# A change to a kernel

A Trainium2 kernel in raw Bass. Each change is traced through the code before it is run; then its result is given, and at the end why.

## The inputs

From the reference program:

~~~python
kernel_name = 'mk_seq_preln_d1_jaxref_r4_1ec1fd'
~~~

The reference program's inputs, by name, type and shape:

~~~text
L0_attn_u: float32 [2, 4096, 256]
L0_attn_W_in: float32 [4640, 256]
L0_attn_conv_w: float32 [4352, 4]
L0_attn_conv_b: float32 [4352]
L0_attn_z_bias: float32 [256]
L0_attn_D: float32 [32]
L0_attn_W_out: float32 [256, 256]
L0_ffn_weight: float32 [256, 256]
L0_ffn_bias: float32 [256]
L0_ffn_delta_w: float32 [256, 8]
L0_ffn_delta_act: float32 [1]
~~~

## The kernel

This version passes the check below. Parts that the changes do not touch are left out, as marked.

~~~python
from contextlib import ExitStack
import concourse.bass as bass
from concourse import mybir
ALU = mybir.AluOpType
ACT = mybir.ActivationFunctionType
F32, F16, BF16, I32 = mybir.dt.float32, mybir.dt.float16, mybir.dt.bfloat16, mybir.dt.int32
AX = mybir.AxisListType
P = 128
D = 256
KT = D // P
NH = 32
HD = D // NH
NS = 64
T = 512
Q = 64
NC = T // Q
NSUB = T // P
NP = NH // 2
HALO = 4
HT = T // 2
# ... lines 21 to 33 left out
W_X, W_Z = NP, NP + 1
# ... lines 35 to 37 left out
class Steps:
    def __init__(self, sem, names, lead=0):
        self.sem, self.names, self.lead = sem, names.split(), lead
    def after(self, name, turn):
        return (turn + self.lead) * len(self.names) + self.names.index(name) + 1
    def turns(self, n):
        return (n + self.lead) * len(self.names)
class Dmas:
    def __init__(self, sem):
        self.sem = sem
    def done(self, n):
        return n * 16 + 16
def build(nc, u, w_in, conv_w, conv_b, z_bias, d_skip, w_out, f_w, f_b, f_dw, f_da, constf, constb, out):
    NB, L, _ = u.shape
    BPB = L // T
    NBLK = NB * BPB
# ... lines 54 to 56 left out
    with ExitStack() as ctx:
        def sb(name, shape, dt=F32):
            return ctx.enter_context(nc.sbuf_tensor(name, shape, dt))
        def sem(name):
            return ctx.enter_context(nc.semaphore(name))
        cs_d = nc.dram_tensor("cs_d", [NBLK, NH, 3, T], BF16).ap()
        ecs_d = nc.dram_tensor("ecs_d", [NBLK, NH, T], F32).ap()
        yd_d = nc.dram_tensor("yd_d", [NBLK, D, T], F32).ap()
        yo_d = nc.dram_tensor("yo_d", [NBLK, NP, P, P], F32).ap()
        CF = sb("CF", [P, constf.shape[1]])
# ... lines 67 to 69 left out
        MK4 = sb("MK4", [P, NP, NSUB])
# ... lines 71 to 73 left out
        WALL = sb("WALL", [P, NP + 2, 2, KT, 2, P], F16)
        WA = sb("WA", [P, KT, 2, P], F16)
        PAR = sb("PAR", [P, NP + 1, 2, 5])
        UNDO = sb("UNDO", [P, 40])
        ZB = sb("ZB", [P, 2])
        DSK = sb("DSK", [P, 2])
        WOT = sb("WOT", [P, 2, D])
        WQT = sb("WQT", [P, KT, 3, D], BF16)
        FBP = sb("FBP", [3, D], BF16)
# ... lines 83 to 89 stand in the diff
        GZ = [sb(f"GZ{e}", [P, 2, T]) for e in range(2)]
        ZS = sb("ZS", [P, 2, T])
        XD = sb("XD", [P, NSUB, NH * 32])
        XW = sb("XW", [P, NSUB, NH * 32])
        WDT = [sb(f"WDT{e}", [P, NSUB, NH]) for e in range(2)]
        AB = sb("AB", [P, 10, P])
        CSP = sb("CSP", [P, 3, P], BF16)
        DM = sb("DM", [P, NP, NSUB, 2])
        D0 = sb("D0", [P, NP, 2 * HD, CS])
        SCR = sb("SCR", [P, NP, 2 * HD, CS])
        BTK = sb("BTK", [P, NSUB, P])
# ... lines 101 to 103 left out
        RS = [sb(f"RS{e}", [KD, NC, Q], BF16) for e in range(2)]
        RM = [sb(f"RM{e}", [KD, NC, 2 * Q], BF16) for e in range(2)]
        YDO = sb("YDO", [P, 4, 2, HT])
# ... lines 107 to 113 stand in the diff
        XQ = sb("XQ", [P, 2 * D], BF16)
        XQT = sb("XQT", [P, 2 * KT, P], BF16)
        POW = sb("POW", [P, NSUB])
# ... lines 117 to 120 left out
        UC = EU[:, 2 * T:4 * T].rearrange("p (s d) -> p s d", s=NSUB)
        XR = [XRB[:, 0, :], XRB[:, 1, :]]
        WRB = [YDO[:, :, :, :].rearrange("p a b t -> p (a b t)").rearrange("p (n d) -> p n d", d=D),
               EU[:, :].rearrange("p (n d) -> p n d", d=D)]
        CWR = sb("CWR", [P, NP + 1, 2, 5])
# ... lines 126 to 131 left out
        FB = GZ[1][0:1, 0, 0:D]
        FBS = sb("FBS", [1, 3, D], BF16)
# ... lines 134 to 152 left out
        w_dve = Steps(sem("w_dve"), "max floor expo scale undo par")
        w_act = Steps(sem("w_act"), "scaled")
        t_pe = Steps(sem("t_pe"), "t")
        t_act = Steps(sem("t_act"), "high", lead=2)
        t_dve = Steps(sem("t_dve"), "low", lead=2)
        o_dve = Steps(sem("o_dve"), "wout amax floor expo inv step inv2 xs clip bits clamp up q wq wq2 wq3 "
                                    "p1 r1 p2 r2 p3")
# ... lines 160 to 167 stand in the diff
        a_pool = Steps(sem("a_pool"), "xw0 xw gz", lead=1)
        h_pe = Steps(sem("h_pe"), "xt d0", lead=1)
        h_act = Steps(sem("h_act"), "xd d0", lead=1)
        h_pool = Steps(sem("h_pool"), "xw0 xw xs", lead=1)
        f_pe = Steps(sem("f_pe"), "b c", lead=3)
        f_act = Steps(sem("f_act"), "b3 b2 c3 c2", lead=3)
        f_dve = Steps(sem("f_dve"), "b0 b1 c0 c1", lead=3)
        f_pool = Steps(sem("f_pool"), "b c", lead=3)
        b_pe = Steps(sem("b_pe"), "t s n d", lead=2)
        b_act = Steps(sem("b_act"), "btk lm", lead=2)
        b_dve = Steps(sem("b_dve"), "carry scan", lead=2)
# ... lines 179 to 190 stand in the diff
        def at(i):
            return bass.ds(i, 1)
        def conv_turn(b, v, last):
# ... lines 194 to 198 left out
        def run_blocks(engine, body):
            body(0, 0, c=False, tail=False)
            body(1, 1, tail=False)
            if UNROLLED:
                for b in range(2, NBLK - 2):
                    body(b, b % 2)
            else:
                with engine.Fori(0, (NBLK - 4) // 2) as k:
                    for p in range(2):
                        body(k * 2 + 2 + p, p)
            body(NBLK - 2, 0, ln=False)
            body(NBLK - 1, 1, a=False, ln=False)
        @blk.sync
        def _(sync):
            for dmas in (*st_out, st_cs, *st_y):
                sync.sem_inc(dmas.sem, dmas.done(0))
            def load_u(b):
                sync.wait_ge(a_pe.sem, a_pe.after("ut1", b - 1))
                sync.dma_start(LNU[:, :, :], u_v[b]).then_inc(ld_u, 16)
            def load_weights(c):
                if c >= 2:
                    sync.wait_ge(t_pe.sem, t_pe.after("t", 3 if c == 2 else 4 * c - 6))
                dst = WRB[c % 2]
                if c == 0:
                    sync.dma_start(dst[:, 0:2, :], w_in[0:D].rearrange("(t p) d -> p t d", p=P)).then_inc(ld_w[0], 16)
                    sync.dma_start(dst[:, 2:4, :], w_in[CH_Z:CH_Z + D].rearrange("(t p) d -> p t d", p=P)
                                   ).then_inc(ld_w[0], 16)
                    for s in range(NSUB):
                        sync.dma_start(dst[s * NH:(s + 1) * NH, 4, :], w_in[CH_A:CH_A + NH]).then_inc(ld_w[0], 16)
# ... lines 228 to 265 left out
            def store_y(b, j, g):
                e = j % 2
                sync.wait_ge(y_act.sem, y_act.after("ysb", g))
# ... lines 269 to 272 left out
            def store_sums(b):
# ... lines 274 to 278 left out
                sync.dma_start(ecs_d[b].rearrange("h (s t) -> s h t", s=NSUB), AB[:, 6, :]).then_inc(st_cs.sem, 16)
            def load_c(b):
# ... lines 281 to 286 left out
                for half in range(2):
                    cols = slice(half * HT, (half + 1) * HT)
                    for ct in range(2):
                        pairs = yo_d[b].rearrange("j (s r) t -> s j r t", s=NSUB)[:, ct * (NP // 2):(ct + 1) * (NP // 2)]
                        for s in range(2):
                            sync.dma_start(YO[half][:, ct, s * P:(s + 1) * P],
                                           pairs[half * 2 + s, :, 0:16, :]).then_inc(ld_y, 16)
                    sync.dma_start(YD[half], yd_d[b].rearrange("(c p) t -> p c t", p=P)[:, :, cols]).then_inc(ld_y, 16)
                sync.wait_ge(c_dve.sem, c_dve.after("res1", b - 1))
                sync.dma_start(UC, u_v[b]).then_inc(ld_uc, 16)
            def store_c(b, half):
                sync.wait_ge(c_dve.sem, c_dve.after(f"out{half}", b))
                sync.dma_start(out_v[b][half], XR[half].rearrange("p (s d) -> p s d", s=2)).then_inc(st_out[half].sem, 16)
# ... lines 300 to 319 left out
            sync.dma_start(LNU[:, :, :], u_v[0]).then_inc(ld_u, 16)
# ... lines 321 to 361 left out
            for half in range(2):
                sync.wait_ge(st_out[half].sem, st_out[half].done(NBLK))
# ... lines 364 to 370 left out
        def _(dve):
# ... lines 372 to 377 left out
            for steps in (t_dve, a_dve, b_dve, m_dve, c_dve):
                dve.sem_inc(steps.sem, steps.turns(0))
# ... lines 380 to 382 left out
            def l_stats(b, tiles):
                for s in tiles:
                    i = v_.bn_stats(STA[:, s, :], LNU[:, s, :])
                if NSUB - 1 in tiles:
                    i.then_inc(l_dve.sem, 1)
            def l_begin(b):
                dve.wait_ge(ld_u, b * 16 + 16)
            def l_sums(b):
                dve.wait_ge(l_dve.sem, l_dve.after("stats", b))
                for s in range(NSUB):
                    i = v_.bn_aggr(MVA[:, s, :], STA[:, s, :])
# ... lines 394 to 405 stand in the diff
                    dve.wait_ge(w_dve.sem, w_dve.after(name, c))
                amax, rs = WS[:, 0, 0:n], WS[:, 1, 0:n]
# ... lines 408 to 414 left out
                v_.tensor_scalar(rs.bitcast(I32), amax.bitcast(I32), -1.0, float((254 + W_EXP) << 23),
                                 ALU.mult, ALU.add).then_inc(w_dve.sem, 1)
# ... lines 417 to 420 left out
                if c == 0:
                    src, dst, back = CWR[:, W_X], PAR[:, W_X], undo[:, 0:2]
                else:
                    pairs = slice(c * 4 - 4, c * 4)
                    src = CWR[:, pairs].rearrange("p n t k -> p (n t) k")
                    dst = PAR[:, pairs].rearrange("p n t k -> p (n t) k")
# ... lines 427 to 431 left out
            def w_low(i):
                bank = ps[2][:, i % 2, :]
                dve.wait_ge(t_act.sem, t_act.after("high", i))
                if i == 2:
                    v_.tensor_tensor(WA[:, :, 1, :], bank[:, 0:D].rearrange("p (k m) -> p k m", k=KT), WA[:, :, 0, :],
                                     ALU.subtract).then_inc(t_dve.sem, 1)
                else:
                    dst = WALL[:, (W_X, W_Z, None, *range(NP))[i]]
                    v_.tensor_tensor(dst[:, :, :, 1, :], bank.rearrange("p (t k m) -> p t k m", t=2, k=KT),
                                     dst[:, :, :, 0, :], ALU.subtract).then_inc(t_dve.sem, 1)
            def conv_first(tv, tile, pair, dst):
                name = "bc"[tile]
                src = (psB, psC)[tile]
# ... lines 445 to 449 left out
                v_.scalar_tensor_tensor(t, tap(src, 1), par[:, 1:2], t, ALU.mult, ALU.add).then_inc(f_dve.sem, 1)
            def scan(b, j, g):
                if j == 0:
                    dve.wait_ge(a_act.sem, a_act.after("d0", b))
                if j == NP // 2:
                    dve.wait_ge(h_act.sem, h_act.after("d0", b))
                dve.wait_ge(b_pe.sem, b_pe.after("n", g))
                v_.tensor_tensor_scan(SCR[:, j].rearrange("n a c -> n (a c)"), D0[:, j].rearrange("n a c -> n (a c)"),
                                      psN, 0.0, ALU.mult, ALU.add).then_inc(b_dve.sem, 1)
# ... lines 459 to 462 left out
            def masked(g):
                dve.wait_ge(b_pe.sem, b_pe.after("s", g))
                dve.wait_ge(b_act.sem, b_act.after("lm", g))
                v_.tensor_tensor(halves(MM[:, :]), psS, halves(LM[:, :]), ALU.mult).then_inc(m_dve.sem, 1)
            def a_low(b, p, i):
                dve.wait_ge(a_pe.sem, a_pe.after(f"ut{i}", b))
                dve.wait_ge(a_act.sem, a_act.after(f"uh{i}", b))
                cols = slice(HALO + i * HT, HALO + (i + 1) * HT)
                v_.scalar_tensor_tensor(UT[p][:, :, 1, cols], split(psG, HT), U_SCALE, UT[p][:, :, 0, cols],
                                        ALU.mult, ALU.subtract).then_inc(a_dve.sem, 1)
            def a_halo(b, p):
                v_.tensor_scalar(UT[p][:, :, :, 0:HALO], UT[1 - p][:, :, :, T:T + HALO], keep[:, at(b * NP)], None,
                                 ALU.mult).then_inc(a_dve.sem, 1)
# ... lines 476 to 480 left out
            def a_relu(b):
                dve.wait_ge(a_act.sem, a_act.after("abs", b))
                v_.tensor_scalar(AB[:, 0, :], psG[:, 0:P], UNDO[:, 4:5], 0.0, ALU.mult, ALU.max).then_inc(a_dve.sem, 1)
            def a_sums(b):
                then = a_then(b)
                dve.wait_ge(a_act.sem, a_act.after("ln", b))
# ... lines 487 to 500 left out
            def a_chunks(b):
# ... lines 502 to 504 left out
                v_.tensor_tensor(DM[:, :, :, :].rearrange("h j s c -> h (j s) c"), ends,
                                 MK4[:, :, :].rearrange("h j s -> h (j s)").unsqueeze(2).broadcast_to([P, NP * NSUB, 2]),
                                 ALU.mult).then_inc(a_dve.sem, 1)
            def c_then(b):
                def then(ins, name):
                    ins.then_inc(c_dve.sem, 1)
                    dve.wait_ge(c_dve.sem, c_dve.after(name, b))
                return then
            def c_res(b, i):
# ... lines 514 to 516 left out
                v_.tensor_tensor(XR[i], psG, UC[:, 2 * i:2 * i + 2, :].rearrange("p s d -> p (s d)"), ALU.add
                                 ).then_inc(c_dve.sem, 1)
            def c_stats(b, i):
                dve.wait_ge(c_dve.sem, c_dve.after(f"res{i}", b))
                for s in range(2):
                    k = v_.bn_stats(STC[:, i, s, :], XR[i][:, s * D:(s + 1) * D])
                k.then_inc(c_dve.sem, 1)
            def c_sums(b, i):
                dve.wait_ge(c_dve.sem, c_dve.after(f"stats{i}", b))
                for s in range(2):
                    k = v_.bn_aggr(MVC[:, i, s, :], STC[:, i, s, :])
                k.then_inc(c_dve.sem, 1)
                dve.wait_ge(c_dve.sem, c_dve.after(f"aggr{i}", b))
                v_.tensor_scalar(VEC[:, i, :], MVC[:, i, :, 1], EPS, None, ALU.add).then_inc(c_dve.sem, 1)
            q_e, q_inv, q_step = QE[:, 0, :], QE[:, 1, :], QE[:, 2, :]
            def exponents(then, x, src):
                then(v_.tensor_reduce(q_e, split(src), AX.X, ALU.max, apply_absolute_value=True), "amax" + x)
                then(v_.tensor_scalar(q_e, q_e, TINY, None, ALU.max), "floor" + x)
                then(v_.tensor_scalar(q_e.bitcast(I32), q_e.bitcast(I32), EXPONENT, None, ALU.bitwise_and), "expo" + x)
                then(v_.tensor_scalar(q_inv.bitcast(I32), q_e.bitcast(I32), -1.0, float(256 << 23), ALU.mult, ALU.add),
# ... lines 537 to 539 left out
            def clipped(then, x):
                then(v_.tensor_scalar(QX[:, :], QX[:, :], 6.0, -6.0, ALU.min, ALU.max), "clip" + x)
            def round_bits(then, x):
                then(v_.tensor_scalar(QM[:, :].bitcast(I32), QX[:, :].bitcast(I32), EXPONENT, None, ALU.bitwise_and),
                     "bits" + x)
            def round_clamp(then, x):
                then(v_.tensor_scalar(QM[:, :], QM[:, :], 1.0, 4.0, ALU.max, ALU.min), "clamp" + x)
            def round_up(then, x):
# ... lines 548 to 561 stand in the diff
                                                  q_inv.unsqueeze(2).broadcast_to([P, 2 * NQB, QB]),
                                                  ALU.mult, ALU.mult), f"xs{i}")
                clipped(c_then(b), str(i))
            def c_quantised(b, i):
                dve.wait_ge(c_dve.sem, c_dve.after(f"q{i}", b))
# ... lines 567 to 570 left out
                v_.tensor_tensor(split(XQ[:, :]), split(QX[:, :]),
                                 q_step.unsqueeze(2).broadcast_to([P, 2 * NQB, QB]), ALU.mult).then_inc(c_dve.sem, 1)
            def c_out(b, i):
                dve.wait_ge(c_pe.sem, c_pe.after(f"ffn{i}", b))
                v_.tensor_tensor(XR[i], psG, XR[i], ALU.add).then_inc(c_dve.sem, 1)
# ... lines 576 to 578 left out
            def o_scale():
                dve.wait_ge(o_pe.sem, o_pe.after("wout", 0))
                o_then(v_.tensor_copy(WOT[:, :, :], split(psG, D)), "wout")
# ... lines 582 to 615 left out
            def body(b, p, a=True, c=True, tail=True, ln=True):
                g0 = b * NP
                for v in range(SLOTS):
# ... lines 619 to 680 left out
                    if v == 6 and ln:
                        l_begin(b + 2)
                        l_stats(b + 2, (0, 1))
                    if v == 7 and ln:
# ... lines 685 to 702 stand in the diff
                        o_round()
                    if v == 16 and not c:
                        o_parts()
            l_begin(0)
# ... lines 707 to 714 stand in the diff
            a_low(0, 0, 0)
            a_low(0, 0, 1)
            v_.memset(UT[0][:, :, :, 0:HALO], 0.0).then_inc(a_dve.sem, 1)
# ... lines 718 to 729 left out
            l_begin(1)
            l_stats(1, range(NSUB))
            l_sums(1)
# ... lines 733 to 740 stand in the diff
            bias_parts()
            carry(0, 0)
            run_blocks(dve, body)
            scan(NBLK - 1, NP - 1, NG - 1)
            masked(NG - 1)
            c_scale(NBLK - 2, 1)
            round_bits(c_then(NBLK - 2), "1")
            round_clamp(c_then(NBLK - 2), "1")
            round_up(c_then(NBLK - 2), "1")
            round_down(c_then(NBLK - 2), "1")
            c_quantised(NBLK - 2, 1)
            c_out(NBLK - 2, 1)
            t = NBLK - 1
            c_res(t, 0)
# ... lines 755 to 761 stand in the diff
            round_clamp(c_then(t), "0")
            round_up(c_then(t), "0")
# ... lines 764 to 770 stand in the diff
            round_clamp(c_then(t), "1")
            round_up(c_then(t), "1")
# ... lines 773 to 776 left out
        def _(pool):
            g_ = nc.gpsimd
            g_.memset(XW[:], 0.0)
            g_.memset(POW[:], -0.5).then_inc(zeroed, 1)
            for steps in (a_pool, h_pool, c_pool):
                pool.sem_inc(steps.sem, steps.turns(0))
            pool.sem_inc(f_pool.sem, f_pool.turns(-1))
            pool.wait_ge(zeroed, 2)
            def add_taps(tv, tile, dst):
# ... lines 786 to 793 stand in the diff
                x = XD[rows, :, :].rearrange("p s (h w) -> p s h w", w=32)
                w = XW[rows, :, :].rearrange("p s (h w) -> p s h w", w=32)
                return g_.tensor_tensor(w[:, :, heads, half:16:2], x[:, :, heads, half * 16:half * 16 + HD],
                                        WDT[p][rows, :, heads].unsqueeze(3).broadcast_to([Q, NSUB, NH // 2, HD]),
                                        ALU.mult)
            def weigh_halves(steps, b, p, ct):
                weighted(ct, 0, p).then_inc(steps.sem, 1)
                pool.wait_ge(steps.sem, steps.after("xw0", b))
                weighted(ct, 1, p).then_inc(steps.sem, 1)
                pool.wait_ge(steps.sem, steps.after("xw", b))
# ... lines 804 to 808 left out
            def h_weighted(b, p):
                pool.wait_ge(b_pe.sem, b_pe.after("n", b * NP - 1))
                pool.wait_ge(h_act.sem, h_act.after("xd", b))
# ... lines 812 to 818 left out
            def a_gate(b, p, ct):
                if ct == 0:
                    pool.wait_ge(a_act.sem, a_act.after("sig", b))
                i = g_.tensor_tensor(GZ[p][:, ct, :], GZ[p][:, ct, :], ZS[:, ct, :], ALU.mult)
                if ct:
                    i.then_inc(a_pool.sem, 1)
            def c_step(b, name, p, i):
                cols = slice(i * HT, (i + 1) * HT)
                if name == "yo":
                    pool.wait_ge(ld_y, (b + 1) * (Y_DMAS * 16))
                    ins = g_.tensor_tensor(YO[i], YO[i], ECS[:, :, cols], ALU.mult)
                elif name == "yd":
                    pool.wait_ge(c_pool.sem, c_pool.after(f"yo{i}", b))
                    ins = g_.tensor_tensor(YO[i], YO[i], YD[i], ALU.add)
                elif name == "yx":
                    pool.wait_ge(h_pool.sem, h_pool.after("xs", b))
                    pool.wait_ge(c_pool.sem, c_pool.after(f"yd{i}", b))
                    ins = g_.tensor_tensor(YO[i], YO[i], XC[p][:, :, cols], ALU.add)
                else:
                    pool.wait_ge(a_pool.sem, a_pool.after("gz", b))
                    pool.wait_ge(c_pool.sem, c_pool.after(f"yx{i}", b))
                    ins = g_.tensor_tensor(YO[i], YO[i], GZ[p][:, :, cols], ALU.mult)
# ... lines 841 to 850 stand in the diff
                    tv = conv_turn(b, v, not a)
                    if front == "X":
# ... lines 853 to 865 left out
                    if v == 9 and ln:
# ... lines 867 to 905 left out
            for i in range(2):
                for name in ("yo", "yd", "yx", "gate"):
                    c_step(NBLK - 1, name, 1, i)
            for i in range(2):
                c_root(NBLK - 1, i)
        @blk.scalar
        def _(act):
            a_ = nc.scalar
            act.wait_ge(ld_const, N_CONST * 16)
            a_.activation(FS[:, 0, 0:2 * NQB], FDW[:, :, :].rearrange("p a b -> p (a b)"), ACT.Tanh, scale=4.0)
            a_.activation(FS[:, 0, 2 * NQB:], FDA[:, :], ACT.Tanh, scale=4.0).then_inc(o_act.sem, 1)
            act.wait_ge(o_act.sem, o_act.after("tanh", 0))
# ... lines 918 to 924 stand in the diff
                act.wait_ge(w_dve.sem, w_dve.after("scale", c))
                for i in range(n):
                    k = a_.activation(WRB[c % 2][:, i, :], WRB[c % 2][:, i, :], ACT.Copy, scale=WS[:, 1, i:i + 1])
                k.then_inc(w_act.sem, 1)
            def w_high(i):
                bank = ps[2][:, i % 2, :]
                act.wait_ge(t_pe.sem, t_pe.after("t", i))
                if i == 2:
                    a_.activation(WA[:, :, 0, :], bank[:, 0:D].rearrange("p (k m) -> p k m", k=KT), ACT.Copy
                                  ).then_inc(t_act.sem, 1)
                else:
                    dst = WALL[:, (W_X, W_Z, None, *range(NP))[i]]
                    a_.activation(dst[:, :, :, 0, :].rearrange("p t k m -> p (t k) m"),
                                  bank.rearrange("p (t m) -> p t m", m=P), ACT.Copy).then_inc(t_act.sem, 1)
            def conv_last(tv, tile, pair, dst):
                name = "bc"[tile]
                src = (psB, psC)[tile]
                par = PAR[:, pair, tile, :]
                act.wait_ge(f_pe.sem, f_pe.after(name, tv))
                a_.activation(halves(dst), tap(src, 3), ACT.Identity, bias=par[:, 4:5], scale=par[:, 3:4]
                              ).then_inc(f_act.sem, 1)
            def conv_next(tv, tile, pair):
                name = "bc"[tile]
                src = (psB, psC)[tile]
                par = PAR[:, pair, tile, :]
                act.wait_ge(f_pool.sem, f_pool.after(name, tv - 1))
                a_.activation(halves(TAP[tile][:, :]), tap(src, 2), ACT.Copy, scale=par[:, 2:3]
                              ).then_inc(f_act.sem, 1)
            def b_tokens(g):
                act.wait_ge(b_pe.sem, b_pe.after("t", g))
                a_.activation(BTK[:, :, :].rearrange("p s c -> p (s c)"), psT, ACT.Copy).then_inc(b_act.sem, 1)
            def decays(g):
                act.wait_ge(b_pe.sem, b_pe.after("d", g))
                act.wait_ge(m_dve.sem, m_dve.after("m", g - 1))
                a_.activation(LM[:, :], psT, ACT.Exp).then_inc(b_act.sem, 1)
            def outputs(j, g, n):
                e = j % 2
# ... lines 962 to 967 stand in the diff
                              ).then_inc(a_act.sem, 1)
            def a_abs(b):
                act.wait_ge(a_pe.sem, a_pe.after("a", b))
                a_.activation(AB[:, 1, :], psG[:, 0:P], ACT.Abs, scale=UNDO[:, 4:5]).then_inc(a_act.sem, 1)
            def a_logs(b):
                act.wait_ge(a_act.sem, a_act.after("abs", b))
                a_.activation(AB[:, 2, :], AB[:, 1, :], ACT.Exp, scale=-1.0).then_inc(a_act.sem, 1)
                act.wait_ge(a_act.sem, a_act.after("e", b))
                a_.activation(AB[:, 3, :], AB[:, 2, :], ACT.Ln, bias=1.0).then_inc(a_act.sem, 1)
            def a_decays(b):
                act.wait_ge(a_dve.sem, a_dve.after("tail", b))
                a_.activation(AB[:, 8, :], AB[:, 7, :], ACT.Exp).then_inc(a_act.sem, 1)
                act.wait_ge(st_cs.sem, st_cs.done(b * CS_DMAS))
                a_.activation(AB[:, 6, :], AB[:, 5, :], ACT.Exp).then_inc(a_act.sem, 1)
            def a_weights(b, p):
# ... lines 983 to 985 left out
                a_.activation(WDT[p][:, :, :].rearrange("p s h -> p (s h)"), psG[:, 0:P], ACT.Copy
                              ).then_inc(a_act.sem, 1)
            def decay_rows(ct):
                jobs = slice(ct * (NP // 2), (ct + 1) * (NP // 2))
                src = psG[:, 0:NP // 2 * NC].rearrange("n (j a c) -> n j a c", a=1, c=NC)
# ... lines 991 to 1010 left out
            def h_tokens(b):
# ... lines 1012 to 1014 left out
                token_rows(1).then_inc(h_act.sem, 1)
            def h_rows(b):
                act.wait_ge(b_dve.sem, b_dve.after("scan", b * NP - 1))
                act.wait_ge(h_pe.sem, h_pe.after("d0", b))
                decay_rows(1).then_inc(h_act.sem, 1)
            def a_z(b, p, ct):
                if ct == 0:
                    act.wait_ge(c_pool.sem, c_pool.after("gate1", b - 2) if not isinstance(b, int) or b >= 2 else 1)
                act.wait_ge(a_pe.sem, a_pe.after(f"z{ct}", b))
                a_.activation(halves(GZ[p][:, ct, :]), (psB, psC)[ct][:, :, 0:HT], ACT.Identity, bias=ZB[:, ct:ct + 1],
                              scale=UNDO[:, 2 + ct:3 + ct]).then_inc(a_act.sem, 1)
            def a_exp(b, p):
                act.wait_ge(a_pool.sem, a_pool.after("gz", b - 1))
                act.wait_ge(a_act.sem, a_act.after("z1", b))
                a_.activation(ZS[:, :, :], GZ[p][:, :, :], ACT.Exp, scale=-1.0).then_inc(a_act.sem, 1)
            def a_sigmoid(b):
                act.wait_ge(a_act.sem, a_act.after("ez", b))
                a_.activation(ZS[:, :, :], ZS[:, :, :], ACT.Ln, bias=1.0).then_inc(a_act.sem, 1)
                act.wait_ge(a_act.sem, a_act.after("lz", b))
                a_.activation(ZS[:, :, :], ZS[:, :, :], ACT.Exp, scale=-1.0).then_inc(a_act.sem, 1)
            def c_tokens(b, i):
# ... lines 1036 to 1040 left out
                a_.activation(XQT[:, :, :].rearrange("p k t -> p (k t)"), psGb, ACT.Copy).then_inc(c_act.sem, 1)
            def body(b, p, a=True, c=True, tail=True, ln=True):
                g0 = b * NP
                for v in range(SLOTS):
# ... lines 1045 to 1052 left out
                    if front == "X":
                        if a:
                            if c:
                                act.wait_ge(c_pool.sem, c_pool.after("gate1", b - 1))
# ... lines 1057 to 1078 left out
                    if v == 4:
                        h_rows(b)
                    if v == 5 and a:
# ... lines 1082 to 1087 stand in the diff
                        a_tokens(b + 1)
                    if v == 15 and c:
                        c_tokens(b - 1, 0)
# ... lines 1091 to 1106 left out
                        a_logs(b + 1)
                    if v == 6 and a:
                        a_weights(b + 1, 1 - p)
# ... lines 1110 to 1115 stand in the diff
            a_high(0, 0, 1)
            w_scaled(1, 8)
            a_abs(0)
# ... lines 1119 to 1131 left out
            for i in range(7, 11):
                w_high(i)
            a_z(0, 0, 0)
# ... lines 1135 to 1140 stand in the diff
            w_scaled(4, 8)
            for i in range(15, 19):
                w_high(i)
            act.wait_ge(w_dve.sem, w_dve.after("par", 4))
            run_blocks(act, body)
            b_tokens(NG - 1)
            outputs(NP - 2, NG - 2, (NG // 2 - 1) * YST_DMAS)
# ... lines 1148 to 1153 stand in the diff
        def _(pe):
            mm = nc.tensor.matmul
            pe.wait_ge(ld_const, N_CONST * 16)
            pe.sem_inc(f_pe.sem, f_pe.turns(-1))
            for steps in (h_pe, b_pe, y_pe, c_pe):
                pe.sem_inc(steps.sem, steps.turns(0))
            def transpose(dst, src, idt=None):
                return nc.tensor.transpose(dst, src, (ident if idt is None else idt))
# ... lines 1162 to 1171 left out
            def products(dst, w, utp, cols, quadrant=False):
# ... lines 1173 to 1187 left out
            def tokens(tv, e, g):
                pe.wait_ge(f_pool.sem, f_pool.after("b", tv))
                pe.wait_ge(b_act.sem, b_act.after("lm", g - 1))
# ... lines 1191 to 1193 left out
            def states(b, j, g):
# ... lines 1195 to 1199 left out
                pe.wait_ge(b_act.sem, b_act.after("btk", g))
# ... lines 1201 to 1216 left out
            def scores(tv, e, g):
                pe.wait_ge(f_pool.sem, f_pool.after("c", tv))
                pe.wait_ge(y_act.sem, y_act.after("ysb", g - 1))
# ... lines 1220 to 1227 left out
            def outputs(b, j, g):
# ... lines 1229 to 1231 left out
                if j == NP // 2:
                    pe.wait_ge(h_act.sem, h_act.after("xd", b))
                pe.wait_ge(y_act.sem, y_act.after("ysb", g - 1))
                pe.wait_ge(m_dve.sem, m_dve.after("m", g))
                for half in range(2):
                    for sub in range(NSUB):
                        t = sub * P + half * Q
                        mm(psY[sub * 32:sub * 32 + 16, Q + half * Q:2 * Q + half * Q], SCR[:, j, :, 2 * sub + half],
                           BC[e][:, 1, t:t + Q], start=True, stop=True)
                for hh in range(2):
                    for sub in range(NSUB):
                        base = j * 64 + hh * 24
                        i = mm(psY[sub * 32:(sub + 1) * 32, 0:Q], XD[:, sub, base:base + 32],
# ... lines 1245 to 1251 stand in the diff
                                      LNU[:, i * 2 + s, k * P:(k + 1) * P])
                x.then_inc(a_pe.sem, 1)
            def a_project(b, p):
                pe.wait_ge(a_act.sem, a_act.after("uh1", b))
                pe.wait_ge(a_dve.sem, a_dve.after("ul1", b))
                for s in range(NSUB):
                    i = products(psG[s * NH:(s + 1) * NH, 0:P], WA[:, :, :, 0:NH], UT[p],
                                 slice(HALO + s * P, HALO + (s + 1) * P), quadrant=True)
# ... lines 1260 to 1263 left out
            def decay_ends(ct, steps):
                jobs = slice(ct * (NP // 2), (ct + 1) * (NP // 2))
                mm(psG[:, 0:NP // 2 * NC], SELH[:, :], DM[:, jobs, :, :].rearrange("h j s c -> h (j s c)"),
                   start=True, stop=True).then_inc(steps.sem, 1)
# ... lines 1268 to 1272 left out
            def x_transpose(p, ct, steps):
                for s in range(NSUB):
                    i = transpose(psG[:, s * P:(s + 1) * P], XC[p][:, ct, s * P:(s + 1) * P])
                i.then_inc(steps.sem, 1)
            def c_project(b, i):
                pe.wait_ge(c_pool.sem, c_pool.after(f"gate{i}", b))
# ... lines 1279 to 1283 left out
            def c_transpose(b, i):
                pe.wait_ge(c_dve.sem, c_dve.after(f"xq{i}", b))
# ... lines 1286 to 1288 left out
            def c_linear(b, i):
                pe.wait_ge(c_act.sem, c_act.after(f"xqt{i}", b))
                for s in range(2):
                    dst = psG[:, s * D:(s + 1) * D]
# ... lines 1293 to 1298 left out
            def body(b, p, a=True, c=True, tail=True, ln=True):
                g0 = b * NP
                def first(v):
                    if v == 0 and a:
                        if tail:
                            pe.wait_ge(c_dve.sem, c_dve.after("out0", b - 2))
# ... lines 1305 to 1315 left out
                    if v == 3:
# ... lines 1317 to 1319 left out
                        else:
                            pe.wait_ge(c_dve.sem, c_dve.after("out0", b - 2))
                        pe.wait_ge(f_pool.sem, f_pool.after("c", -1 if first_block(b) else conv_turn(b - 1, 10, False)))
                        x_transpose(p, 1, h_pe)
                    if v == 4:
                        pe.wait_ge(h_act.sem, h_act.after("xd", b))
                        h_rows(b)
                    if v == 9 and c:
                        if tail:
                            pe.wait_ge(c_dve.sem, c_dve.after("out1", b - 2))
# ... lines 1330 to 1333 left out
                    if v == 11 and c:
                        pe.wait_ge(c_dve.sem, c_dve.after("res0", b - 1))
                        c_project(b - 1, 1)
                    if v == 12 and a:
                        if c:
                            pe.wait_ge(c_dve.sem, c_dve.after("res1", b - 1))
# ... lines 1340 to 1346 left out
                    if v == 15 and c:
                        if a:
                            pe.wait_ge(a_act.sem, a_act.after("xd", b + 1))
                        else:
                            pe.wait_ge(c_dve.sem, c_dve.after("res1", b - 1))
# ... lines 1352 to 1363 left out
                def second(v):
                    if v == 5 and a:
                        pe.wait_ge(h_act.sem, h_act.after("d0", b))
                        a_weights(b + 1)
                    if v == 6 and tail:
                        if a:
                            pe.wait_ge(a_act.sem, a_act.after("wdt", b + 1))
                        else:
                            pe.wait_ge(h_act.sem, h_act.after("d0", b))
# ... lines 1373 to 1473 left out
            pe.wait_ge(c_dve.sem, c_dve.after("out0", last - 1))
# ... lines 1475 to 1477 left out
            pe.wait_ge(c_dve.sem, c_dve.after("out1", last - 1))
            c_project(last, 0)
            pe.wait_ge(c_dve.sem, c_dve.after("res0", last))
            c_project(last, 1)
            pe.wait_ge(c_dve.sem, c_dve.after("res1", last))
            c_transpose(last, 0)
            c_linear(last, 0)
            pe.wait_ge(c_dve.sem, c_dve.after("out0", last))
# ... lines 1486 to 1519 left out
        args.append(nc.dram_tensor(name, a.shape, mybir.dt.from_np(a.dtype), kind="ExternalInput").ap())
# ... lines 1521 to 1530 left out
~~~

## The check

Each version is built for the chip and then run in the instruction-level simulator with its race detector on. The run must end, and the outputs must be finite and agree with the reference within bounds. A version can fail by a data race, a semaphore race, a deadlock, NaN or inf, wrong values, a read of memory that it has not written, or a refusal by the build. The simulator fills memory that was never written with NaN and refuses most reads of bytes that still belong to an earlier tile.

## Change 1, to the kernel above

~~~diff
--- before.py
+++ after.py
@@ -83,7 +83,7 @@
         UT = [sb(f"UT{e}", [P, KT, 2, HALO + T], F16) for e in range(2)]
         LNU = sb("LNU", [P, NSUB, D])
         STA, MVA = sb("STA", [P, NSUB, 6]), sb("MVA", [P, NSUB, 2])
-        VEA, RSTDA = sb("VEA", [P, NSUB]), sb("RSTDA", [P, NSUB])
+        VEA, RSTDA, NBA = sb("VEA", [P, NSUB]), sb("RSTDA", [P, NSUB]), sb("NBA", [P, NSUB])
         BC = [sb(f"BC{e}", [P, 2, T]) for e in range(2)]
         TAP = [sb(f"TAP{i}", [P, T]) for i in range(2)]
         XC = [sb(f"XC{e}", [P, 2, T]) for e in range(2)]
@@ -107,7 +107,7 @@
         EU = sb("EU", [P, 4 * T])
         XRB = sb("XRB", [P, 2, 2 * D])
         STC, MVC = sb("STC", [P, 2, 2, 6]), sb("MVC", [P, 2, 2, 2])
-        VEC, RSTDC = sb("VEC", [P, 2, 2]), sb("RSTDC", [P, 2, 2])
+        VEC, RSTDC, NBC = sb("VEC", [P, 2, 2]), sb("RSTDC", [P, 2, 2]), sb("NBC", [P, 2, 2])
         QX = sb("QX", [P, 2 * D])
         QM = sb("QM", [P, 2 * D])
         QE = sb("QE", [P, 3, 2 * NQB])
@@ -160,8 +160,9 @@
         r_dve = Steps(sem("r_dve"), "b1 s1 b2 s2 b3")
         o_act = Steps(sem("o_act"), "tanh down up")
         o_pe = Steps(sem("o_pe"), "wout wq")
-        l_dve = Steps(sem("l_dve"), "stats aggr eps norm0 norm1")
-        l_pool = Steps(sem("l_pool"), "rstd")
+        l_dve = Steps(sem("l_dve"), "stats aggr eps")
+        l_act = Steps(sem("l_act"), "norm0 norm1")
+        l_pool = Steps(sem("l_pool"), "rstd shift")
         a_pe = Steps(sem("a_pe"), "ut0 ut1 a wdt d0 xt z0 z1")
         a_act = Steps(sem("a_act"), "uh0 uh1 abs e ln wd ecs wdt d0 xd z0 z1 ez lz sig", lead=1)
         a_dve = Steps(sem("a_dve"), "ul0 ul1 halo relu dt cs tail p1 r1 p2 r2 p3 dm", lead=1)
@@ -179,12 +180,13 @@
         m_dve = Steps(sem("m_dve"), "m", lead=2)
         y_pe = Steps(sem("y_pe"), "y", lead=2)
         y_act = Steps(sem("y_act"), "ysb", lead=2)
-        c_dve = Steps(sem("c_dve"), "res0 stats0 aggr0 eps0 res1 norm0 amax0 floor0 expo0 inv0 step0 xs0 clip0 stats1 "
-                                    "bits0 clamp0 up0 q0 xq0 aggr1 eps1 norm1 amax1 floor1 expo1 inv1 step1 "
+        c_dve = Steps(sem("c_dve"), "res0 stats0 aggr0 eps0 res1 amax0 floor0 expo0 inv0 step0 xs0 clip0 stats1 "
+                                    "bits0 clamp0 up0 q0 xq0 aggr1 eps1 amax1 floor1 expo1 inv1 step1 "
                                     "out0 xs1 clip1 bits1 clamp1 up1 q1 xq1 out1", lead=1)
         c_act = Steps(sem("c_act"), "xqt0 xqt1", lead=1)
+        n_act = Steps(sem("n_act"), "norm0 norm1", lead=1)
         c_pe = Steps(sem("c_pe"), "wot0 wot1 xqt0 ffn0 xqt1 ffn1", lead=1)
-        c_pool = Steps(sem("c_pool"), "yo0 yd0 yx0 gate0 yo1 yd1 yx1 gate1 rstd0 rstd1", lead=1)
+        c_pool = Steps(sem("c_pool"), "yo0 yd0 yx0 gate0 yo1 yd1 yx1 gate1 rstd0 shift0 rstd1 shift1", lead=1)
         blk = ctx.enter_context(nc.Block())
         N_CONST = 8 + 2 * NSUB + 3
         N_RC = 8
@@ -394,12 +396,6 @@
                 i.then_inc(l_dve.sem, 1)
                 dve.wait_ge(l_dve.sem, l_dve.after("aggr", b))
                 v_.tensor_scalar(VEA[:, :], MVA[:, :, 1], EPS, None, ALU.add).then_inc(l_dve.sem, 1)
-            def l_norm(b, half):
-                dve.wait_ge(l_pool.sem, l_pool.after("rstd", b))
-                for s in (half * 2, half * 2 + 1):
-                    i = v_.tensor_scalar(LNU[:, s, :], LNU[:, s, :], MVA[:, s, 0:1], RSTDA[:, s:s + 1],
-                                         ALU.subtract, ALU.mult)
-                i.then_inc(l_dve.sem, 1)
             def w_scales(c, n):
                 def then(ins, name):
                     ins.then_inc(w_dve.sem, 1)
@@ -548,14 +544,8 @@
                 then(v_.scalar_tensor_tensor(QX[:, :], QM[:, :], MAGIC, QX[:, :], ALU.mult, ALU.add), "up" + x)
             def round_down(then, x):
                 then(v_.scalar_tensor_tensor(QX[:, :], QM[:, :], -MAGIC, QX[:, :], ALU.mult, ALU.add), "q" + x)
-            def c_norm(b, i):
-                dve.wait_ge(c_pool.sem, c_pool.after(f"rstd{i}", b))
-                for s in range(2):
-                    cols = slice(s * D, (s + 1) * D)
-                    k = v_.tensor_scalar(QX[:, cols], XR[i][:, cols], MVC[:, i, s, 0:1], RSTDC[:, i, s:s + 1],
-                                         ALU.subtract, ALU.mult)
-                k.then_inc(c_dve.sem, 1)
-                dve.wait_ge(c_dve.sem, c_dve.after(f"norm{i}", b))
+            def c_exponents(b, i):
+                dve.wait_ge(n_act.sem, n_act.after(f"norm{i}", b))
                 exponents(c_then(b), str(i), QX[:, :])
             def c_scale(b, i):
                 c_then(b)(v_.scalar_tensor_tensor(split(QX[:, :]), split(QX[:, :]), FS[:, 2, 2 * NQB:2 * NQB + 1],
@@ -685,18 +675,14 @@
                         l_stats(b + 2, (2, 3))
                     if v == 8 and ln:
                         l_sums(b + 2)
-                    if v == 9 and ln:
-                        l_norm(b + 2, 0)
-                    if v == 10 and ln:
-                        l_norm(b + 2, 1)
                     if v == 12 and c:
-                        c_norm(b - 1, 0)
+                        c_exponents(b - 1, 0)
                     if v == 14 and c:
                         round_up(c_then(b - 1), "0")
                         round_down(c_then(b - 1), "0")
                         c_quantised(b - 1, 0)
                     if v == 16 and c:
-                        c_norm(b - 1, 1)
+                        c_exponents(b - 1, 1)
                     if v == 7 and not c:
                         o_scale()
                     if v == 11 and not c:
@@ -707,8 +693,6 @@
             l_stats(0, range(NSUB))
             l_sums(0)
             w_scales(0, 5)
-            l_norm(0, 0)
-            l_norm(0, 1)
             w_low(0)
             w_low(1)
             w_low(2)
@@ -733,8 +717,6 @@
             w_scales(3, 8)
             for i in range(11, 15):
                 w_low(i)
-            l_norm(1, 0)
-            l_norm(1, 1)
             w_scales(4, 8)
             for i in range(15, 19):
                 w_low(i)
@@ -755,7 +737,7 @@
             c_stats(t, 0)
             c_sums(t, 0)
             c_res(t, 1)
-            c_norm(t, 0)
+            c_exponents(t, 0)
             c_scale(t, 0)
             c_stats(t, 1)
             round_bits(c_then(t), "0")
@@ -764,7 +746,7 @@
             round_down(c_then(t), "0")
             c_quantised(t, 0)
             c_sums(t, 1)
-            c_norm(t, 1)
+            c_exponents(t, 1)
             c_out(t, 0)
             c_scale(t, 1)
             round_bits(c_then(t), "1")
@@ -786,8 +768,11 @@
                 name = "bc"[tile]
                 pool.wait_ge(f_dve.sem, f_dve.after(name + "1", tv))
                 g_.tensor_tensor(dst, dst, TAP[tile][:, :], ALU.add).then_inc(f_pool.sem, 1)
-            def root(dst, src, steps):
-                g_.tensor_tensor(dst, src, POW[:, 0:src.shape[1]], ALU.pow).then_inc(steps.sem, 1)
+            def root(dst, shift, mean, var, steps, name, turn):
+                g_.tensor_scalar(shift, mean, -1.0, None, ALU.mult)
+                g_.tensor_tensor(dst, var, POW[:, 0:var.shape[1]], ALU.pow).then_inc(steps.sem, 1)
+                pool.wait_ge(steps.sem, steps.after(name, turn))
+                g_.tensor_tensor(shift, shift, dst, ALU.mult).then_inc(steps.sem, 1)
             def weighted(ct, half, p):
                 rows = slice(half * Q, (half + 1) * Q)
                 heads = slice(ct * (NH // 2), (ct + 1) * (NH // 2))
@@ -841,10 +826,10 @@
                 ins.then_inc(c_pool.sem, 1)
             def c_root(b, i):
                 pool.wait_ge(c_dve.sem, c_dve.after(f"eps{i}", b))
-                root(RSTDC[:, i, :], VEC[:, i, :], c_pool)
+                root(RSTDC[:, i, :], NBC[:, i, :], MVC[:, i, :, 0], VEC[:, i, :], c_pool, f"rstd{i}", b)
             def l_root(b):
                 pool.wait_ge(l_dve.sem, l_dve.after("eps", b))
-                root(RSTDA[:, :], VEA[:, :], l_pool)
+                root(RSTDA[:, :], NBA[:, :], MVA[:, :, 0], VEA[:, :], l_pool, "rstd", b)
             def body(b, p, a=True, c=True, tail=True, ln=True):
                 for v in range(SLOTS):
                     front = FRONT[v]
@@ -918,7 +903,7 @@
             a_.activation(FS[:, 2, :], FS[:, 0, :], ACT.Exp, scale=-0.5 * LN2).then_inc(o_act.sem, 1)
             a_.activation(FS[:, 1, :], FS[:, 0, :], ACT.Exp, scale=0.5 * LN2).then_inc(o_act.sem, 1)
             a_.preload_act_table_set("natural_log_exp_and_others")
-            for steps in (t_act, a_act, h_act, b_act, y_act, c_act):
+            for steps in (t_act, a_act, h_act, b_act, y_act, c_act, n_act):
                 act.sem_inc(steps.sem, steps.turns(0))
             act.sem_inc(f_act.sem, f_act.turns(-1))
             def w_scaled(c, n):
@@ -962,6 +947,23 @@
                 act.wait_ge(st_y[e].sem, st_y[e].done(n))
                 act.wait_ge(y_pe.sem, y_pe.after("y", g))
                 a_.activation(YSB[e][:, :], psY, ACT.Copy).then_inc(y_act.sem, 1)
+            def l_norm(b, half):
+                act.wait_ge(l_pool.sem, l_pool.after("shift", b))
+                for s in (half * 2, half * 2 + 1):
+                    i = a_.activation(LNU[:, s, :], LNU[:, s, :], ACT.Identity, bias=NBA[:, s:s + 1],
+                                      scale=RSTDA[:, s:s + 1])
+                i.then_inc(l_act.sem, 1)
+            def c_norm(b, i):
+                if i:
+                    act.wait_ge(c_dve.sem, c_dve.after("xq0", b))
+                else:
+                    act.wait_ge(c_dve.sem, c_dve.after("xq1", b - 1))
+                act.wait_ge(c_pool.sem, c_pool.after(f"shift{i}", b))
+                for s in range(2):
+                    cols = slice(s * D, (s + 1) * D)
+                    k = a_.activation(QX[:, cols], XR[i][:, cols], ACT.Identity, bias=NBC[:, i, s:s + 1],
+                                      scale=RSTDC[:, i, s:s + 1])
+                k.then_inc(n_act.sem, 1)
             def a_high(b, p, i):
                 act.wait_ge(a_pe.sem, a_pe.after(f"ut{i}", b))
                 a_.activation(UT[p][:, :, 0, HALO + i * HT:HALO + (i + 1) * HT], split(psG, HT), ACT.Copy, scale=U_SCALE
@@ -1082,6 +1084,14 @@
                         a_decays(b + 1)
                     if v == 7 and tail:
                         c_tokens(b - 2, 1)
+                    if v == 10 and ln:
+                        l_norm(b + 2, 0)
+                    if v == 11 and ln:
+                        l_norm(b + 2, 1)
+                    if v == 12 and c:
+                        c_norm(b - 1, 0)
+                    if v == 16 and c:
+                        c_norm(b - 1, 1)
                     if v == 12 and a:
                         a_rows(b + 1)
                     if v == 13 and a:
@@ -1110,6 +1120,8 @@
                     if v == 15 and a:
                         a_sigmoid(b + 1)
             w_scaled(0, 5)
+            l_norm(0, 0)
+            l_norm(0, 1)
             for i in range(3):
                 w_high(i)
             a_high(0, 0, 0)
@@ -1135,6 +1147,8 @@
             a_z(0, 0, 1)
             a_exp(0, 0)
             a_sigmoid(0)
+            l_norm(1, 0)
+            l_norm(1, 1)
             w_scaled(3, 8)
             for i in range(11, 15):
                 w_high(i)
@@ -1148,6 +1162,8 @@
             decays(NG - 1)
             outputs(NP - 1, NG - 1, (NG // 2 - 1) * YST_DMAS)
             c_tokens(NBLK - 2, 1)
+            c_norm(NBLK - 1, 0)
+            c_norm(NBLK - 1, 1)
             c_tokens(NBLK - 1, 0)
             c_tokens(NBLK - 1, 1)
         @blk.tensor
@@ -1245,7 +1261,7 @@
                                MM[:, (hh * NSUB + sub) * Q:(hh * NSUB + sub + 1) * Q], start=hh == 0, stop=hh == 1)
                 i.then_inc(y_pe.sem, 1)
             def u_transpose(b, i):
-                pe.wait_ge(l_dve.sem, l_dve.after("norm1" if i else "norm0", b))
+                pe.wait_ge(l_act.sem, l_act.after(f"norm{i}", b))
                 for s in range(2):
                     for k in range(KT):
                         x = transpose(psG[:, k * HT + s * P:k * HT + (s + 1) * P],
~~~

### Trace

1. Hunks in order, with what each touches.
- `NBA` [P,4] and `NBC` [P,2,2] are added, 16 bytes per partition each.
- `l_dve` drops norm0/norm1 (5 to 3 names). `l_act` is new (2 names, no lead). `l_pool` becomes "rstd shift".
- `c_dve` drops norm0/norm1. `n_act` is new (2 names, lead 1). `c_pool` gains shift0/shift1.
- The DVE `l_norm` is removed. `c_norm` becomes `c_exponents`, which waits on `n_act`. DVE call sites in the body, prologue and tail change to match.
- Pool `root` now also makes shift = -mean·rstd. `c_root` and `l_root` pass the new operands.
- ACT gets the `n_act` lead increment, `l_norm`, `c_norm`, body slots 10, 11, 12 and 16, two prologue places and one tail place.
- PE `u_transpose` waits on `l_act`.

2. Semaphore values.
- `l_pool` has no lead, so rstd(b) is 2b+1 and shift(b) is 2b+2. `root` increments twice, and its inner wait uses "rstd" with turn b. For b=0 it waits for 1, then makes 2; for b=1 it waits for 3, then makes 4.
- `l_dve` gives stats 3b+1, aggr 3b+2 and eps 3b+3, one increment each from `l_stats`, `bn_aggr` and the EPS add.
- `n_act` starts at `turns(0)` = 2. norm0(0) = 3, norm1(0) = 4, norm0(1) = 5. ACT adds it in the same loop as its other leads.
- In `c_pool`, each rstd is directly followed by its shift within one `root` call. The old order put rstd0 and rstd1 last, so the new list matches. The lead is `turns(0)`, computed from the new length.

3. Is the Pool RAW on `shift` closed? `g_.tensor_scalar(shift, mean, ...)` carries no increment. The next instruction, the pow, increments, and Pool waits for that value before `g_.tensor_tensor(shift, shift, dst, ...)`. The Trainium skill's GPSIMD reference says consecutive Pool instructions are no barrier between Q7 cores, but each core starts N+1 only after its share of N. It also says completion needs all eight cores, with writes drained. Completion of the pow therefore implies every core has finished the tensor_scalar. The operands also stay on their own partitions. The read of `dst` is covered by the same wait.

4. New operands.
- `MVA[:, :, 0]` is [P,4] against `NBA[:, :]` [P,4]. `MVC[:, i, :, 0]` is [P,2] against `NBC[:, i, :]` [P,2]. All are fp32 SBUF, legal for Pool.
- ACT Identity takes a [P,1] scale and bias, the form `conv_last` already uses. x·rstd − mean·rstd equals the old formula up to fp32 rounding.
- NBA and NBC are written by Pool before ACT reads them, through the shift waits.

5. Removed `l_norm`: does anything now let `MVA` be overwritten while Pool reads it? DVE `l_sums(b+1)` follows `l_begin(b+1)`, which waits on `ld_u`. That load was issued after `a_pe.after("ut1", b)`. PE waited on `l_act` norm1(b), and ACT waited on shift(b). The Pool read of MVA is before shift(b) completes. The same chain protects RSTDA and NBA against ACT's reads. For b=0, load 1 waits for ut1(0) too.

6. LNU itself. ACT writes it in place after shift(b) ← eps ← stats, so the DVE `bn_stats` reads and the DMA are behind it. PE reads halves 0 and 1 after norm0 and norm1. The next load comes after ut1, and PE matmuls finish in order, so ut0 is included.

7. `c_norm` and QX. The old DVE write was ordered against QX readers by DVE waits.
- ACT half 0 waits for xq1(b-1), the last QX read of the previous turn. For b=0 that is at most the lead value of `c_dve`, so it passes at once. Is QX still in use by the `o_` weight steps? Half 0 also waits for shift0(0) ← eps0(0), which DVE issues in body 1, after body 0's `o_round` and `o_parts`. The waits inside `o_then` lie in left-out lines.
- Half 1 waits for xq0(b), and `c_quantised(b, 0)` is the last QX reader of half 0.
- The amax read follows `n_act`.

8. XR, MVC, NBC and RSTDC. ACT reads XR[i] after eps_i ← stats_i ← res_i. `c_out(b, i)` overwrites XR[i], and DVE has by then passed `c_exponents(b, i)`, which waits for norm_i(b). The next `bn_aggr` into `MVC[:, i]` and the next eps_i are likewise after that DVE wait. Pool's MVC read and ACT's NBC read both precede norm_i, so they are ordered.

9. Prologue cycles?
- ACT does `w_scaled(0, 5)` and then `l_norm(0, ·)`. DVE issues `l_sums(0)` before `w_scales(0, 5)`, so eps(0) needs nothing later on ACT. Pool's `l_root(0)` place is left out, but DVE formerly waited for it before `w_low(0)`, so it could not depend on `w_low(0)` or anything behind that.
- `l_norm(1, ·)` comes after `a_sigmoid(0)` and before `w_scaled(3, 8)`. DVE has `l_sums(1)` ahead of `w_scales(3, 8)`. The load needs ut1(0), done early. Pool work for block 0 (xw0, xw, gz) needs at most sig(0), already issued by ACT. `l_root(1)`'s exact place is left out.

10. Steady state, body b.
- DVE `l_sums(b+2)` is in slot 8, Pool has an `if v == 9 and ln`, and ACT normalises in 10 and 11. PE transposes later.
- Slot 12: ACT needs shift0(b-1), while DVE has eps0 before res1 before amax0. res1 needs PE `c_project(b-1, 1)` in slot 11, which depends on res0 and gate1, not on this ACT instruction.
- Slot 16: ACT needs xq0 (DVE slot 14) and eps1. `c_tokens(b-1, 0)` is in ACT slot 15, ahead of it, so ffn0 and out0 do not hang on norm1 through ACT order. xq1(b-1) is made in the next body, before its slot 12. The slots of `c_sums` and of Pool's `c_root` are left out, as is the place of ACT's decays within a slot, so this rests on the order of names.

11. Tail, t = NBLK-1. ACT does `c_tokens(t-1, 1)`, `c_norm(t, 0)`, `c_norm(t, 1)` and `c_tokens(t, 0)`.
- c_norm(t,0) needs xq1(t-1), which DVE makes in `c_quantised(NBLK-2, 1)`, and shift0(t).
- c_norm(t,1) needs xq0(t) and shift1(t). DVE issues `c_quantised(t, 0)` and `c_sums(t, 1)` before `c_exponents(t, 1)` and before `c_out(t, 0)`.
- xq0 does not need xqt0. ffn0 needs `c_tokens(t, 0)`, which follows c_norm(t,1), and DVE waits for ffn0 only after norm1. No cycle. Pool runs root 0 and then root 1, with eps waits as the only ones on another engine.

12. Weighing. No printed line gives a race or a wrong count. The riskiest new access is ACT's write of QX, closed by `act.wait_ge(c_dve.sem, c_dve.after("xq0", b))` and its xq1 twin. Pool's un-incremented tensor_scalar is closed by the wait on the following rstd. The residual risk is a slot-order deadlock in left-out lines. The forecast is that the version passes.

Verdict before the run: it passes the check (chance of passing: 82 in 100).

### Result

The version passed the check. It also gave the right result on a Trainium2 chip.

## Why change 1 passed

A near version deadlocked:

~~~text
DeadlockException: Deadlock detected!
simulate(): machine quiescent with 39 timeline(s) still parked — deadlock:
  core 0 I-10469: parked on SemWait { wait: SyncWait { sync_type: semaphore, id: 129, ant_name: Some("a_pe"), wait_mode: sem_ge_imm, wait_value: Some(23), wait_reg: None }, receive_overhead_ns: 8 }
  core 0 I-18709: parked on SemWait { wait: SyncWait { sync_type: semaphore, id: 138, ant_name: Some("f_dve"), wait_mode: sem_ge_imm, wait_value: Some(134), wait_reg: None }, receive_overhead_ns: 29 }
  core 0 I-2858: parked on SemWait { wait: SyncWait { sync_type: semaphore, id: 148, ant_name: Some("n_act"), wait_mo
~~~

From that version to this one:

~~~diff
--- before.py
+++ after.py
@@ -904,5 +904,5 @@
             a_.activation(FS[:, 1, :], FS[:, 0, :], ACT.Exp, scale=0.5 * LN2).then_inc(o_act.sem, 1)
             a_.preload_act_table_set("natural_log_exp_and_others")
-            for steps in (t_act, a_act, h_act, b_act, y_act, c_act):
+            for steps in (t_act, a_act, h_act, b_act, y_act, c_act, n_act):
                 act.sem_inc(steps.sem, steps.turns(0))
             act.sem_inc(f_act.sem, f_act.turns(-1))
~~~

The easiest break is the base value of the new semaphore. `n_act = Steps(sem("n_act"), "norm0 norm1", lead=1)` makes `after("norm0", b)` equal (b+1)·2+1, so `c_exponents(0, 0)` waits for 3. The lead of 2 comes only from the ACT loop `for steps in (t_act, a_act, h_act, b_act, y_act, c_act, n_act):` with `act.sem_inc(steps.sem, steps.turns(0))`. Then `c_norm(0, 0)` raises 2 to 3 and DVE goes on.

The near version lacks `n_act` in that loop. `c_norm(0, 0)` then brings the count only to 1. The next increment, in `c_norm(0, 1)`, sits behind `act.wait_ge(c_dve.sem, c_dve.after("xq0", b))`, and DVE makes xq0 only after the norm0 wait. Even that increment would give just 2.

The message shows a wait parked on `n_act`; its value is cut off, so 3 is likely, taken from the code. `a_pe` 23 is z0 of block 2, which body 1 works towards, the body where `c_exponents(0, 0)` first runs. `f_dve` 134 is b1 of turn 30. Both fit a stall there.

The deciding rule is the code's own `Steps` arithmetic: a counter with a lead needs `turns` of its first turn added once, which for `n_act` is `turns(0)`. The QX and shift waits are also present, and the simulator and chip runs both passed.

The trace in hindsight. Step 2 decided it: `n_act` "starts at `turns(0)` = 2. norm0(0) = 3, norm1(0) = 4, norm0(1) = 5", and it names the ACT loop that adds the lead. Step 7 closes the QX overwrite with the xq0 and xq1 waits, and step 11 orders the tail correctly.

Steps 7, 9 and 10 rested partly on left-out lines: the `o_` waits inside `o_then`, the place of `l_root(1)` and what Pool does before it, and the slots of `c_sums` and `c_root`. The passing run settles that these give no deadlock or reported race in the tested program. Step 12 called the QX write the riskiest access; the near run shows that the `n_act` lead was just as necessary.

To carry over. When a change adds a semaphore counter whose wait values include a lead, compute the first wait by hand and find the one line that adds that lead. Then check whether the next increment sits behind the waiting engine, which turns a missing lead into a deadlock.
